# A change to a kernel

A Trainium2 kernel in raw Bass. Each change is traced through the code before it is run; then its result is given, and at the end why.

## The kernel

This version passes the check below. Parts that the changes do not touch are left out, as marked.

~~~python
from contextlib import ExitStack
import numpy as np
import concourse.bass as bass
from concourse import mybir
F32 = mybir.dt.float32
F32R = mybir.dt.float32r
BF16 = mybir.dt.bfloat16
I32 = mybir.dt.int32
ALU = mybir.AluOpType
ACT = mybir.ActivationFunctionType
AXX = mybir.AxisListType.X
P = 128
PREPARE = 6
LN_EPS = 1e-5
NORM_MIN = 1e-12
FREE_SCATTER = 2
FREE_MUL = 2
FREE_DOWN = 3
FREE_ROWS = 2
class Turn:
    def __init__(self, value, least=None):
        self.value = value
        self.fixed = least is None
        self.least = value if least is None else least
    def plus(self, n):
        return Turn(self.value + n, None if self.fixed else self.least + n)
    @property
    def parity(self):
        return self.least % 2
    def count(self, per, more):
        return self.value * per + more
def wait(eng, sem, turn, per, more):
    least = turn.least * per + more
    if turn.fixed and least <= 0:
        return
    assert least > 0
    eng.wait_ge(sem, turn.count(per, more))
class Chain:
    def __init__(self, eng, sem, per):
        self.eng, self.sem, self.per = eng, sem, per
    def begin(self, turn, done=0):
        self.turn, self.n = turn, done
    def link(self, instruction):
        self.n += 1
        instruction.then_inc(self.sem, 1)
        wait(self.eng, self.sem, self.turn, self.per, self.n)
    def end(self):
        assert self.n == self.per, (self.n, self.per)
def build(nc, x_in, w_qkva, gamma_in, router_in, w0_in, w1_in, wo_in, out):
    G, S, D = x_in.shape
    E, _, H = w0_in.shape
    CAP = (2 * S // E + 3) // 4 * 4
    KD = D // P
    TILES = S // P
    HT = TILES // 2
    T = HT * P
    NCH = 3 * D // P
    HC = -(-H // P)
    HLAST = H - (HC - 1) * P
    ROW = D + 4
    GT1, GT2, EX1, TOK = D, D + 1, D + 2, D + 3
    ESLOTS = G * CAP
    NSLOT = E * ESLOTS
    FT = ESLOTS // T
    FJ = T // P
    NTOK = G * S
    WCOL = 2 * KD * P + D
    STAGES = 4
    XSLOTS = 3
    XG = TILES * D
    assert (G, KD, TILES, FT, T, FJ) == (8, 2, 8, 4, 512, 4) and E * 16 <= P
    slots = nc.dram_tensor("slots", [NSLOT + 2 * S, ROW], F32, kind="Internal").ap()
    sums = nc.dram_tensor("sums", [NTOK + T, D], F32, kind="Internal").ap()
    with ExitStack() as ctx:
        def sb(name, shape, dt=F32):
            return ctx.enter_context(nc.sbuf_tensor(name, shape, dt))
        def sem(name):
            return ctx.enter_context(nc.semaphore(name))
# ... lines 79 to 84 left out
        xTlo = sb("xTlo", [P, 2, KD, T], F32R)
        wThi = sb("wThi", [P, KD, 3 * D], F32R)
        wTlo = sb("wTlo", [P, KD, 3 * D], F32R)
        sig = sb("sig", [P, KD, T])
        y = sb("y", [P, 2, KD, T])
        z = sb("z", [P, 2, KD, T])
        x2nT = sb("x2nT", [P, KD, T])
        fill = sb("fill", [P, FJ, ROW])
        whi = sb("whi", [P, HC, WCOL], F32R)
        wlo = sb("wlo", [P, HC, WCOL], F32R)
        stage = sb("stage", [P, STAGES, WCOL])
        hhi = sb("hhi", [P, 3, T], F32R)
        hlo = sb("hlo", [P, 3, T], F32R)
        ident = sb("ident", [P, P])
        before = sb("before", [P, P], BF16)
# ... lines 100 to 123 left out
        dl = sb("dl", [P, TILES, E])
        ex = sb("ex", [P, TILES, E])
        sm = sb("sm", [P, TILES])
        rs = sb("rs", [P, TILES])
        raw = sb("raw", [P, TILES, E])
        eq = sb("eq", [P, TILES, E])
        gate = sb("gate", [P, 2, TILES])
        top = sb("top", [P, 2, TILES])
        mask = sb("mask", [P, 2, TILES, E], BF16)
        cnt1 = sb("cnt1", [P, E])
        pos = sb("pos", [P, 2, TILES, E])
# ... lines 135 to 139 left out
        gslot = sb("gslot", [P, 2, FJ])
        wraw = rows[:, 0].rearrange("p j c -> p (j c)")[:, 0:NCH * D].rearrange("p (c d) -> p c d", c=NCH)
        rows2 = xring[:, 2 * XG:2 * XG + ROWS2].rearrange("p (b j c) -> p b j c", b=2, j=FJ)
        ysb = xring[:, 0:2 * FJ * D].rearrange("p (b j c) -> p b j c", b=2, j=FJ)
        gel = sig
        hf = y[:, 0]
        bank = [ctx.enter_context(nc.psum_tensor(f"bank{i}", [P, 512], F32)) for i in range(8)]
        tA = bank[0:2]
        pa, pkv, pq = bank[2], bank[3], bank[4]
        tC = bank[5:7]
        lg = bank[7][:, 0:TILES * E]
        cum = bank[7][:, 128:128 + 2 * TILES * E]
        tot = bank[7][:, 384:384 + E]
        up = [bank[2:4], bank[5:7]]
        yb = [bank[4], bank[7]]
        x_loaded = [sem(f"x_loaded{h}") for h in range(2)]
        consts_loaded = sem("consts_loaded")
        wq_loaded = sem("wq_loaded")
        consts_made = sem("consts_made")
        fill_made = sem("fill_made")
        fill_id = sem("fill_id")
        prefilled = sem("prefilled")
        sums_tail = sem("sums_tail")
        wq_t = sem("wq_t")
        wq_hi = sem("wq_hi")
        wq_lo = sem("wq_lo")
        consts_raw = sem("consts_raw")
        stats_chain1 = sem("stats_chain1")
        fac_chain1 = sem("fac_chain1")
        stats_chain2 = sem("stats_chain2")
        choose_chain = sem("choose_chain")
# ... lines 171 to 197 left out
        masks = sem("masks")
# ... lines 199 to 204 left out
        w_split0 = sem("w_split0")
# ... lines 206 to 225 left out
        def stand_apart(eng):
            eng.sem_inc(apart[eng], 1)
        def xslot(g, h, j, n=1):
            at = (g.value % XSLOTS) * XG + (h * HT + j) * D
            return xring[:, bass.ds(at, n * D)]
        def pipeline(eng, stage_fn):
            for i in range(-2, 2):
                stage_fn(Turn(i))
            with eng.Fori(2, G - 2, 2) as i:
                stage_fn(Turn(i, 2))
                stage_fn(Turn(i + 1, 3))
            for i in range(G - 2, G + 2):
                stage_fn(Turn(i))
        def live(i, ahead):
            return True if not i.fixed else 0 <= i.value + ahead < G
        def experts(eng, fn):
            with eng.Fori(0, E - 1) as e:
                fn(Turn(e, 0), False)
            fn(Turn(E - 1), True)
        def weight_loads(sync, e, hc):
            n = P if hc < HC - 1 else HLAST
            c = slice(hc * P, hc * P + n)
            s = hc % STAGES
            ev = e.value
            for k, w in enumerate((w0_in, w1_in)):
                src = w[bass.ds(ev, 1), :, c].rearrange("o (k p) h -> p (o k) h", p=P)
                dst = stage[:, s, k * KD * P:(k + 1) * KD * P].rearrange("p (k h) -> p k h", k=KD)[:, :, 0:n]
                sync.dma_start(dst, src).then_inc(w_staged[s], 16)
            sync.dma_start(stage[0:n, s, 2 * KD * P:WCOL],
                           wo_in[bass.ds(ev, 1), c, :].rearrange("o h m -> h (o m)")).then_inc(w_staged[s], 16)
        per_stage = [len(range(s, HC, STAGES)) for s in range(STAGES)]
        first_chunks = {-1: range(0, 2), 0: range(2, 6), 1: range(6, HC)}
        def staged(eng, e, hc):
            s = hc % STAGES
            wait(eng, w_staged[s], e, 48 * per_stage[s], 48 * (hc // STAGES + 1))
        def chunk_before(hc):
            return hc - STAGES if hc >= STAGES else max(c for c in range(HC) if c % STAGES == hc) - HC
        @block.sync
        def _(sync):
            def wait_apart(signal, turn, per, more):
                wait(sync, signal, turn, per, more)
                if not turn.fixed:
                    stand_apart(sync)
            def ring_half(g, h):
                at = (g.value % XSLOTS) * XG + h * HT * D
                return xring[:, bass.ds(at, HT * D)].rearrange("p (j c) -> p j c", j=HT)
            def load_x(g, h):
                if not g.fixed or g.value >= XSLOTS:
                    wait_apart(x1_stored[h], g, 16, -16 * (XSLOTS - 1))
                    wait_apart(norm2, g, 2, -2 * XSLOTS + h + 1)
                wait_apart(x_loaded[h], g, 16, 0)
                sync.dma_start(
                    ring_half(g, h),
                    x_in[bass.ds(g.value, 1), h * T:(h + 1) * T, :].rearrange("o (j p) c -> p (o j) c", p=P),
                ).then_inc(x_loaded[h], 16)
            def store_x1(g, h):
                wait_apart(x1_done, g, 2, h + 1)
                wait_apart(x1_stored[h], g, 16, 0)
                sync.dma_start(
                    sums[0:NTOK, :].rearrange("(g t) c -> g t c", g=G)[bass.ds(g.value, 1), h * T:(h + 1) * T, :]
                    .rearrange("o (j p) c -> p (o j) c", p=P),
                    ring_half(g, h),
                ).then_inc(x1_stored[h], 16)
            load_x(Turn(0), 0)
            sync.dma_start(wraw, w_qkva.rearrange("(c p) d -> p c d", p=P)).then_inc(wq_loaded, 16)
            sync.dma_start(gamma[:, :], gamma_in.rearrange("(k p) -> p k", p=P),
                           allow_slow_non_contiguous=True).then_inc(consts_loaded, 16)
            sync.dma_start(router[:, :, :], router_in.rearrange("(k p) e -> p k e", p=P)).then_inc(consts_loaded, 16)
            load_x(Turn(0), 1)
            load_x(Turn(1), 0)
            load_x(Turn(1), 1)
            for hc in range(STAGES):
                weight_loads(sync, Turn(0), hc)
            sync.wait_ge(fill_made, 1)
            sync.dma_start(sums[NTOK:NTOK + T, :].rearrange("(p j) c -> p j c", p=P),
                           fill[:, :, 0:D]).then_inc(sums_tail, 16)
            for n in range(E * FT):
                sync.dma_start(slots[n * T:(n + 1) * T, :].rearrange("(p j) c -> p j c", p=P),
                               fill[:, :, :]).then_inc(prefilled, 16)
                if n == FT:
                    load_x(Turn(2), 0)
                    load_x(Turn(2), 1)
            def step(i):
                for h in range(2):
                    if not i.fixed or i.value < G + 1:
                        store_x1(i.plus(-1), h)
                    if not i.fixed or i.value + 2 < G:
                        load_x(i.plus(2), h)
            def first_weights(a, b):
                for hc in range(a, b):
                    sync.wait_ge(w_split0, chunk_before(hc) + 1)
                    weight_loads(sync, Turn(0), hc)
            first_weights(STAGES, 2 * STAGES)
            step(Turn(1))
            first_weights(2 * STAGES, HC)
            with sync.Fori(2, G - 2) as i:
                step(Turn(i, 2))
            for i in range(G - 2, G + 1):
                step(Turn(i))
            def load_rows(e, t):
                wait_apart(rows_free, e, FT, t + 1)
                sync.wait_ge(scatter_done, 2 * (t + 1) + FREE_SCATTER)
                src = slots[0:NSLOT, :].rearrange("(e s) c -> e s c", e=E)[bass.ds(e.value, 1), t * T:(t + 1) * T, :]
                sync.dma_start(rows2[:, t % 2], src.rearrange("o (p j) c -> p (o j) c", p=P)).then_inc(
                    rows_loaded[t % 2], 16)
            last_there = G - 1 - (G - 1 - 2) % XSLOTS
            for h in range(2):
                sync.wait_ge(x1_stored[h], 16 * (last_there + 1))
            sync.wait_ge(norm2, 2 * (last_there + 1))
            load_rows(Turn(0), 0)
            sync.wait_ge(w_split0, HC)
            def expert(e, last):
                for t in range(FT):
                    if t < FT - 1:
                        load_rows(e, t + 1)
                    elif not last:
                        load_rows(e.plus(1), 0)
                        for hc in range(HC):
                            wait_apart(w_split, e, HC, HC + chunk_before(hc) + 1)
                            weight_loads(sync, e.plus(1), hc)
                    if last:
                        wait_apart(rows_free, e, FT, t + 1 + FREE_ROWS)
                        a, b = t * NTOK // FT, (t + 1) * NTOK // FT
                        sync.dma_start(out.rearrange("g s c -> (g s) c")[a:b, :].rearrange("(p j) c -> p (j c)", p=P),
                                       sums[a:b, :].rearrange("(p j) c -> p (j c)", p=P)).then_inc(out_stored, 16)
            experts(sync, expert)
            sync.wait_ge(out_stored, 16 * FT)
        @block.gpsimd
        def _(pool):
# ... lines 355 to 359 left out
            pool.affine_select(out=ident[:, :], in_=ident[:, :], compare_op=ALU.not_equal, fill=1.0, base=0,
                               pattern=[[-1, P]], channel_multiplier=1)
            pool.affine_select(out=before[:, :], in_=before[:, :], compare_op=ALU.is_gt, fill=0.0, base=0,
                               pattern=[[1, P]], channel_multiplier=-1)
            pool.memset(nhalf[:, :], -0.5)
            pool.memset(phalf[:, :], 0.5)
            pool.memset(ones[:, :], 1.0)
            pool.memset(fill[:, :, 0:TOK], 0.0)
            pool.iota(fill[:, :, TOK].bitcast(I32), pattern=[[1, FJ]], base=NTOK,
                      channel_multiplier=FJ).then_inc(fill_made, 1)
            pool.iota(rank[:, :], pattern=[[-1, E]], base=E, channel_multiplier=0,
# ... lines 371 to 376 left out
            pool.memset(expert_no[:, :], 0.0).then_inc(consts_made, 1)
            def first_weights(hc):
                pool.wait_ge(w_hi0, hc + 1)
                pool.tensor_tensor(wlo[:, hc, :], stage[:, hc % STAGES, :], whi[:, hc, :].bitcast(F32),
                                   ALU.subtract).then_inc(w_split0, 1)
            def powers1(g, h):
                wait(pool, stats1, g, 2, h + 1)
                pool.tensor_tensor(pw1[:, h, 0, :], ve1[:, h, 0, :], nhalf[:, :], ALU.pow)
                pool.tensor_tensor(pw1[:, h, 1, :], ve1[:, h, 1, :], phalf[:, :], ALU.pow).then_inc(pow1, 1)
            def powers2(g, h):
                wait(pool, stats2, g, 2, h + 1)
                pool.tensor_tensor(sc2[:, h, :], ve2[:, h, :], nhalf[:, :], ALU.pow).then_inc(pow2, 1)
            def scatter(g, k, a, b):
                if k == 0 and a == 0:
                    pool.wait_ge(prefilled, 16 * E * FT)
                    wait(pool, norm2, g, 2, 2)
                    wait(pool, routed, g, 1, 1)
                    stand_apart(pool)
                for t in range(a, b):
                    pool.indirect_dma_start(slots[:, :], bass.IndirectOffsetOnAxis(sloti[:, g.parity, k, t:t + 1], 0),
                                            rows[:, g.parity, t, :], None).then_inc(scattered, 16)
            def end_scatter(g):
                wait(pool, scattered, g, 16 * 2 * TILES, 16 * 2 * TILES)
                pool.sem_inc(scatter_done, 1)
            def step(i):
                S, B, C, Dg = (live(i, n) for n in (2, 0, -1, -2))
                first = first_chunks.get(i.value, ()) if i.fixed else ()
                if Dg:
                    scatter(i.plus(-2), 0, 0, 2)
                if C:
                    powers2(i.plus(-1), 1)
                for hc in first[0:len(first) // 2]:
                    first_weights(hc)
                if Dg:
                    scatter(i.plus(-2), 0, 2, TILES)
                if S:
                    powers1(i.plus(2), 0)
                if Dg:
                    scatter(i.plus(-2), 1, 0, TILES)
                if B:
                    powers2(i, 0)
                if S:
                    powers1(i.plus(2), 1)
                for hc in first[len(first) // 2:]:
                    first_weights(hc)
                if Dg:
                    end_scatter(i.plus(-2))
# ... lines 424 to 427 left out
            def expert(e, last):
                for t in range(FT):
                    wait(pool, y_read, e, FT * FJ, FJ * (t + 1) + FJ)
                    stand_apart(pool)
                    for j in range(FJ):
                        idx = rows2[:, t % 2, j, TOK:TOK + 1].bitcast(I32)
                        pool.indirect_dma_start(sums[:, :], bass.IndirectOffsetOnAxis(idx, 0),
                                                ysb[:, t % 2, j, :], None, compute_op=ALU.add).then_inc(added, 16)
                    wait(pool, added, e, 16 * FJ * FT, 16 * FJ * (t + 1))
                    pool.sem_inc(rows_free, 1)
            experts(pool, expert)
        @block.scalar
        def _(act):
            act.sem_inc(y_read, FJ)
            act.wait_ge(consts_loaded, 32)
            def sigmoid(g, h, ch):
                wait(act, a_done, g, 4, 2 * h + ch + 1)
                act.activation(sig[:, ch, :], pa[:, :], ACT.Sigmoid).then_inc(sig_done, 1)
            def normalise1(g, h):
                wait(act, fac1, g, 2, h + 1)
                wait(act, t1, g, 2, h)
                for j in range(HT):
                    last = act.activation(xn[:, j, :], xslot(g, h, j), ACT.Identity,
                                          bias=nb1[:, h, j:j + 1], scale=sc1[:, h, j:j + 1])
                last.then_inc(norm1, 1)
            def split1(g, h):
                wait(act, t1, g, 2, h + 1)
                for k in range(KD):
                    act.activation(xThi[:, h, k, :], tA[k][:, :], ACT.Copy, scale=gamma[:, k:k + 1]).then_inc(split_hi, 1)
            def normalise2(g, h):
                wait(act, fac2, g, 2, h + 1)
                wait(act, t2, g, 2, h - 1)
                wait(act, scatter_done, g, 1, FREE_SCATTER - 1)
                for j in range(HT):
                    last = act.activation(rows[:, g.parity, h * HT + j, 0:D], xslot(g, h, j), ACT.Identity,
                                          bias=nb2[:, h, j:j + 1], scale=sc2[:, h, j:j + 1])
                last.then_inc(norm2, 1)
            def read_t2(g, h):
                wait(act, t2, g, 2, h + 1)
                wait(act, logits, g, 2, h)
                for k in range(KD):
                    act.activation(x2nT[:, k, :], tC[k][:, :], ACT.Copy).then_inc(x2nT_done, 1)
            def exponent(g):
                wait(act, shifted, g, 1, 1)
                act.activation(ex[:, :, :], dl[:, :, :], ACT.Exp).then_inc(exps, 1)
            act.wait_ge(wq_t, 1)
            for k in range(KD):
                for a, b in ((0, 512), (512, NCH * P)):
                    act.activation(wThi[:, k, a:b], bank[2 * k + a // 512][:, 0:b - a], ACT.Copy).then_inc(wq_hi, 1)
            def first_weights(hc):
                staged(act, Turn(0), hc)
                act.activation(whi[:, hc, :], stage[:, hc % STAGES, :], ACT.Copy).then_inc(w_hi0, 1)
            def step(i):
                A, B, C, Dg = live(i, 1), live(i, 0), live(i, -1), live(i, -2)
                first = first_chunks.get(i.value, ()) if i.fixed else ()
                if Dg:
                    exponent(i.plus(-2))
                if B:
                    sigmoid(i, 0, 0)
                if A:
                    normalise1(i.plus(1), 0)
                for hc in first[0:len(first) // 2]:
                    first_weights(hc)
                if C:
                    normalise2(i.plus(-1), 0)
                if B:
                    sigmoid(i, 0, 1)
                if A:
                    split1(i.plus(1), 0)
                if B:
                    sigmoid(i, 1, 0)
                if C:
                    read_t2(i.plus(-1), 0)
                if A:
                    normalise1(i.plus(1), 1)
                if C:
                    normalise2(i.plus(-1), 1)
                if B:
                    sigmoid(i, 1, 1)
                if C:
                    read_t2(i.plus(-1), 1)
                for hc in first[len(first) // 2:]:
                    first_weights(hc)
                if A:
                    split1(i.plus(1), 1)
            pipeline(act, step)
            def prepare(e, t):
                for k in range(KD):
                    wait(act, ft, e, KD * FT, KD * t + k + 1)
                    act.activation(xThi[:, t % 2, k, :], tA[k][:, :], ACT.Copy).then_inc(fx_hi, 1)
            prepare(Turn(0), 0)
            for h in range(2):
                act.wait_ge(x1_stored[h], 16 * G)
            def next_weights(e, hc):
                staged(act, e.plus(1), hc)
                wait(act, down, e, HC * FT, HC * (FT - 1) + hc + 1 + FREE_DOWN)
                act.activation(whi[:, hc, :], stage[:, hc % STAGES, :], ACT.Copy).then_inc(w_hi, 1)
            def expert(e, last):
                for t in range(FT):
                    fetch = t == FT - 1 and not last
                    for hc in range(HC):
                        n = P if hc < HC - 1 else HLAST
                        c = HC * t + hc
                        wait(act, up0, e, HC * FT, c + 1)
                        act.activation(gel[0:n, hc % 2, :], up[hc % 2][0][0:n, :],
                                       ACT.Gelu_apprx_tanh).then_inc(gelu_done, 1)
                        wait(act, mul_done, e, HC * FT, c + 1 + FREE_MUL)
                        user = c - 3 if hc >= 3 else c - hc - HC + max(q for q in range(HC) if q % 3 == hc)
                        wait(act, down, e, HC * FT, user + 1 + FREE_DOWN)
                        act.activation(hhi[0:n, hc % 3, :], hf[0:n, hc % 2, :], ACT.Copy).then_inc(h_hi, 1)
                        if hc == PREPARE and (t < FT - 1 or not last):
                            prepare(*(e, t + 1) if t < FT - 1 else (e.plus(1), 0))
                        if fetch and hc >= 3:
                            next_weights(e, hc - 3)
                    wait(act, down, e, HC * FT, HC * (t + 1) + FREE_DOWN)
                    wait(act, gate_done, e, FT, t + 1)
                    wait(act, rows_free, e, FT, t + 1)
                    for j in range(FJ):
                        act.activation(ysb[:, t % 2, j, :], yb[j // 2][:, (j % 2) * D:(j % 2 + 1) * D], ACT.Copy,
                                       scale=gslot[:, t % 2, j:j + 1]).then_inc(y_read, 1)
                    if fetch:
                        for hc in range(HC - 3, HC):
                            next_weights(e, hc)
            experts(act, expert)
        @block.vector
        def _(dve):
            dve.sem_inc(w_split, HC)
            dve.sem_inc(mul_done, FREE_MUL)
            dve.wait_ge(consts_loaded, 32)
            dve.wait_ge(consts_made, 1)
            in_stats1 = Chain(dve, stats_chain1, 4)
            in_fac1 = Chain(dve, fac_chain1, 8)
            in_stats2 = Chain(dve, stats_chain2, 4)
            in_choose = Chain(dve, choose_chain, 14)
            in_place = Chain(dve, place_chain, 9)
            in_gate = Chain(dve, gate_chain, FT + 1)
            def statistics1(g, h):
# ... lines 565 to 574 left out
                dve.tensor_scalar(ve1[:, h, 0, :], mv1[:, h, :, 1], LN_EPS, None, ALU.add)
                dve.tensor_scalar(ve1[:, h, 1, :], mv1[:, h, :, 1], float(D), None, ALU.mult).then_inc(stats1, 1)
            def factors1(g, h):
                wait(dve, pow1, g, 2, h + 1)
                in_fac1.begin(g, 4 * h)
                in_fac1.link(dve.tensor_tensor(nrm[:, :], pw1[:, h, 0, :], pw1[:, h, 1, :], ALU.mult))
                in_fac1.link(dve.tensor_scalar(rec[:, :], nrm[:, :], NORM_MIN, None, ALU.max))
                in_fac1.link(dve.reciprocal(rec[:, :], rec[:, :]))
                in_fac1.link(dve.scalar_tensor_tensor(out=sc1[:, h, :], in0=pw1[:, h, 0, :], scalar=float(D) ** 0.5,
                                                      in1=rec[:, :], op0=ALU.mult, op1=ALU.mult))
                dve.scalar_tensor_tensor(out=nb1[:, h, :], in0=mv1[:, h, :, 0], scalar=-1.0, in1=sc1[:, h, :],
                                         op0=ALU.mult, op1=ALU.mult).then_inc(fac1, 1)
            def split1(g, h):
                for k in range(KD):
                    wait(dve, split_hi, g, 4, 2 * h + k + 1)
                    dve.scalar_tensor_tensor(out=xTlo[:, h, k, :], in0=tA[k][:, :], scalar=gamma[:, k:k + 1],
                                             in1=xThi[:, h, k, :].bitcast(F32), op0=ALU.mult,
                                             op1=ALU.subtract).then_inc(split_lo, 1)
            def recurrence(g, h, ch):
                n = 2 * h + ch + 1
                wait(dve, sig_done, g, 4, n)
                wait(dve, kv_done, g, 4, n)
                dve.tensor_tensor_scan(y[:, h, ch, :], sig[:, ch, :], pkv[:, :],
                                       0.0 if h == 0 else y[:, 0, ch, T - 1:T], ALU.mult, ALU.add).then_inc(scan_done, 1)
                wait(dve, scan_done, g, 4, n)
                wait(dve, q_done, g, 4, n)
                wait(dve, back, g, 2, h - 1)
                dve.tensor_tensor(z[:, h, ch, :], pq[:, :], y[:, h, ch, :], ALU.mult).then_inc(z_done, 1)
            def residual(g, h):
                wait(dve, back, g, 2, h + 1)
                for m in range(HT // 2):
                    at = xslot(g, h, 2 * m, 2)
                    last = dve.tensor_tensor(at, at, tC[m][:, :], ALU.add)
                last.then_inc(x1_done, 1)
            def statistics2(g, h):
                wait(dve, x1_done, g, 2, h + 1)
                stand_apart(dve)
                in_stats2.begin(g, 2 * h)
                for j in range(HT):
                    last = dve.bn_stats(st2[:, h, j, :], xslot(g, h, j))
                in_stats2.link(last)
                stand_apart(dve)
                for j in range(HT):
                    last = dve.bn_aggr(mv2[:, h, j, :], st2[:, h, j, :])
                in_stats2.link(last)
                dve.tensor_scalar(ve2[:, h, :], mv2[:, h, :, 1], LN_EPS, None, ALU.add).then_inc(stats2, 1)
            def factors2(g, h):
                wait(dve, pow2, g, 2, h + 1)
                dve.scalar_tensor_tensor(out=nb2[:, h, :], in0=mv2[:, h, :, 0], scalar=-1.0, in1=sc2[:, h, :],
                                         op0=ALU.mult, op1=ALU.mult).then_inc(fac2, 1)
            def over_experts(ap):
                return ap.unsqueeze(2).to_broadcast([P, TILES, E])
            lg3 = lg.rearrange("p (t e) -> p t e", e=E)
            cum4 = cum.rearrange("p (k t e) -> p k t e", k=2, e=E)
            ranks = rank[:, :].unsqueeze(1).to_broadcast([P, TILES, E])
            def shift(g):
                wait(dve, logits, g, 2, 2)
                in_choose.begin(g)
                in_choose.link(dve.reduce_max(mx[:, :], lg3, AXX))
                dve.tensor_tensor(dl[:, :, :], lg3, over_experts(mx[:, :]), ALU.subtract).then_inc(shifted, 1)
            def choose(g):
                wait(dve, exps, g, 1, 1)
                link = in_choose.link
                link(dve.reduce_sum(sm[:, :], ex[:, :, :], AXX))
                link(dve.reciprocal(rs[:, :], sm[:, :]))
                link(dve.tensor_tensor(raw[:, :, :], ex[:, :, :], over_experts(rs[:, :]), ALU.mult))
                for k in range(2):
                    p = raw if k == 0 else ex
                    link(dve.reduce_max(gate[:, k, :], p[:, :, :], AXX))
                    link(dve.tensor_tensor(eq[:, :, :], p[:, :, :], over_experts(gate[:, k, :]), ALU.is_equal))
                    link(dve.tensor_tensor(dl[:, :, :], eq[:, :, :], ranks, ALU.mult))
                    link(dve.reduce_max(top[:, k, :], dl[:, :, :], AXX))
                    ins = dve.tensor_tensor(mask[:, k, :, :], dl[:, :, :], over_experts(top[:, k, :]), ALU.is_equal)
                    if k == 0:
                        link(ins)
                        link(dve.scalar_tensor_tensor(
                            out=ex[:, :, :].rearrange("p t e -> p (t e)"),
                            in0=mask[:, 0, :, :].rearrange("p t e -> p (t e)"), scalar=0.0,
                            in1=raw[:, :, :].rearrange("p t e -> p (t e)"), op0=ALU.is_equal, op1=ALU.mult))
                    else:
                        ins.then_inc(masks, 1)
                in_choose.end()
            def place(g):
                wait(dve, counted, g, 1, 1)
                in_place.begin(g)
                link = in_place.link
                link(dve.tensor_scalar(cnt1[:, :], tot, float(CAP), None, ALU.min))
                dve.tensor_tensor(pos[:, 0, :, :], cum4[:, 0], mask[:, 0, :, :], ALU.mult)
                link(dve.tensor_tensor(pos[:, 1, :, :], cum4[:, 1],
                                       cnt1[:, :].unsqueeze(1).to_broadcast([P, TILES, E]), ALU.add))
                link(dve.tensor_tensor(pos[:, 1, :, :], pos[:, 1, :, :], mask[:, 1, :, :], ALU.mult))
                link(dve.reduce_sum(psel[:, :, :].rearrange("p k t -> p (k t)"),
                                    pos[:, :, :, :].rearrange("p k t e -> p (k t) e"), AXX))
                flat = [a[:, :, :].rearrange("p k t -> p (k t)")
                        for a in (psel, gate, keep, top, slotf, sloti[:, g.parity])]
                psel2, gate2, keep2, top2, slotf2, sloti2 = flat
                row = rows[:, g.parity]
                dve.scalar_tensor_tensor(out=keep2, in0=psel2, scalar=float(CAP), in1=gate2,
                                         op0=ALU.is_lt, op1=ALU.mult)
                link(dve.scalar_tensor_tensor(out=slotf2, in0=top2, scalar=-float(ESLOTS), in1=psel2,
                                              op0=ALU.mult, op1=ALU.add))
                link(dve.scalar_tensor_tensor(out=slotf2, in0=slotf2, scalar=slotbase[:, :], in1=dump[:, :],
                                              op0=ALU.add, op1=ALU.subtract))
                link(dve.scalar_tensor_tensor(out=slotf2, in0=keep2, scalar=0.0, in1=slotf2,
                                              op0=ALU.not_equal, op1=ALU.mult))
                wait(dve, scatter_done, g, 1, FREE_SCATTER - 1)
                dve.tensor_tensor(sloti2, slotf2, dump[:, :], ALU.add)
                dve.tensor_copy(row[:, :, GT1:GT2 + 1], keep[:, :, :].rearrange("p k t -> p t k"))
                dve.tensor_scalar(row[:, :, EX1], top[:, 0, :], -1.0, float(E), ALU.mult, ALU.add)
                dve.tensor_copy(row[:, :, TOK].bitcast(I32), tokid[:, :]).then_inc(routed, 1)
                wait(dve, routed, g, 1, 1)
                link(dve.tensor_scalar(slotbase[:, :], slotbase[:, :], float(CAP), None, ALU.add))
                link(dve.tensor_scalar(tokid[:, :], tokid[:, :], float(S), None, ALU.add))
                in_place.end()
            for k in range(KD):
                for m, (a, b) in enumerate(((0, 512), (512, NCH * P))):
                    dve.wait_ge(wq_hi, 2 * k + m + 1)
                    dve.tensor_tensor(wTlo[:, k, a:b], bank[2 * k + m][:, 0:b - a],
                                      wThi[:, k, a:b].bitcast(F32), ALU.subtract).then_inc(wq_lo, 1)
            def step(i):
                S, A, B, C, Dg = (live(i, n) for n in (2, 1, 0, -1, -2))
                if Dg:
                    shift(i.plus(-2))
                if A:
                    factors1(i.plus(1), 0)
                if C:
                    residual(i.plus(-1), 0)
                if B:
                    recurrence(i, 0, 0)
                if C:
                    statistics2(i.plus(-1), 0)
                if Dg:
                    choose(i.plus(-2))
                if C:
                    factors2(i.plus(-1), 0)
                if B:
                    recurrence(i, 0, 1)
                if C:
                    residual(i.plus(-1), 1)
                if Dg:
                    place(i.plus(-2))
                if C:
                    statistics2(i.plus(-1), 1)
                if A:
                    split1(i.plus(1), 0)
                    factors1(i.plus(1), 1)
                if B:
                    recurrence(i, 1, 0)
                if C:
                    factors2(i.plus(-1), 1)
                if S:
                    statistics1(i.plus(2), 0)
                if B:
                    recurrence(i, 1, 1)
                if S:
                    statistics1(i.plus(2), 1)
                if A:
                    split1(i.plus(1), 1)
            pipeline(dve, step)
            def prepare(e, t):
                p = t % 2
                wait(dve, rows_loaded[p], e, 16 * FT // 2, 16 * (t // 2 + 1))
                dve.scalar_tensor_tensor(out=gsel[:, 0, :], in0=rows2[:, p, :, EX1], scalar=expert_no[:, :],
                                         in1=rows2[:, p, :, GT1], op0=ALU.is_equal, op1=ALU.mult)
                in_gate.begin(e, t)
                in_gate.link(dve.scalar_tensor_tensor(out=gsel[:, 1, :], in0=rows2[:, p, :, EX1],
                                                      scalar=expert_no[:, :], in1=rows2[:, p, :, GT2],
                                                      op0=ALU.not_equal, op1=ALU.mult))
                dve.tensor_tensor(gslot[:, p, :], gsel[:, 0, :], gsel[:, 1, :], ALU.add).then_inc(gate_done, 1)
                for k in range(KD):
                    wait(dve, fx_hi, e, KD * FT, KD * t + k + 1)
                    dve.tensor_tensor(xTlo[:, p, k, :], tA[k][:, :], xThi[:, p, k, :].bitcast(F32),
                                      ALU.subtract).then_inc(fx_lo, 1)
            prepare(Turn(0), 0)
            def next_weights(e, hc):
                wait(dve, w_hi, e, HC, hc + 1)
                dve.tensor_tensor(wlo[:, hc, :], stage[:, hc % STAGES, :], whi[:, hc, :].bitcast(F32),
                                  ALU.subtract).then_inc(w_split, 1)
            def expert(e, last):
                for t in range(FT):
                    fetch = t == FT - 1 and not last
                    for hc in range(HC):
# ... lines 757 to 760 left out
                        dve.tensor_tensor(hf[0:n, hc % 2, :], up[hc % 2][1][0:n, :], gel[0:n, hc % 2, :],
                                          ALU.mult).then_inc(mul_done, 1)
                        wait(dve, h_hi, e, HC * FT, c + 1)
                        dve.tensor_tensor(hlo[0:n, hc % 3, :], hf[0:n, hc % 2, :], hhi[0:n, hc % 3, :].bitcast(F32),
                                          ALU.subtract).then_inc(h_lo, 1)
                        if hc == PREPARE and t < FT - 1:
                            prepare(e, t + 1)
# ... lines 768 to 778 left out
        def _(pe):
# ... lines 780 to 782 left out
            PARTS = ((0, 0), (0, 1), (1, 0))
# ... lines 784 to 796 left out
            def transpose1(g, h):
                wait(pe, norm1, g, 2, h + 1)
                wait(pe, split_lo, g, 4, 2 * h)
                for j in range(HT):
                    for k in range(KD):
                        last = pe.transpose(tA[k][:, j * P:(j + 1) * P], xn[:, j, k * P:(k + 1) * P], ident[:, :])
                last.then_inc(t1, 1)
            def transpose_back(g, h):
                wait(pe, z_done, g, 4, 2 * h + 2)
                if h == 0:
                    wait(pe, x2nT_done, g, 4, 0)
                else:
                    wait(pe, x1_done, g, 2, 1)
                for j in range(HT):
                    for k in range(KD):
                        at = (j % 2) * D + k * P
                        last = pe.transpose(tC[j // 2][:, at:at + P], z[:, h, k, j * P:(j + 1) * P], ident[:, :])
                last.then_inc(back, 1)
            def transpose2(g, h):
                wait(pe, norm2, g, 2, h + 1)
                if h == 0:
                    wait(pe, x1_done, g, 2, 2)
                else:
                    wait(pe, x2nT_done, g, 4, 2)
                for j in range(HT):
                    for k in range(KD):
                        last = pe.transpose(tC[k][:, j * P:(j + 1) * P], rows[:, g.parity, h * HT + j, k * P:(k + 1) * P], ident[:, :])
                last.then_inc(t2, 1)
            def route(g, h):
                wait(pe, x2nT_done, g, 4, 2 * h + 2)
                if h == 0:
                    wait(pe, routed, g, 1, 0)
                for j in range(HT):
                    for k in range(KD):
                        at = (h * HT + j) * E
                        last = pe.matmul(lg[:, at:at + E], x2nT[:, k, j * P:(j + 1) * P], router[:, k, :],
                                         start=k == 0, stop=k == KD - 1)
                last.then_inc(logits, 1)
            def count(g):
                wait(pe, masks, g, 1, 1)
                cum4 = cum.rearrange("p (k t e) -> p k t e", k=2, e=E)
                for t in range(TILES):
                    pe.matmul(cum4[:, :, t, :], before[:, :], mask[:, :, t, :], start=True, stop=t == 0)
                    for u in range(t):
                        pe.matmul(cum4[:, :, t, :], ones[:, :], mask[:, :, u, :], start=False, stop=u == t - 1)
                for t in range(TILES):
                    last = pe.matmul(tot, ones[:, :], mask[:, 0, t, :], start=t == 0, stop=t == TILES - 1)
                last.then_inc(counted, 1)
            pe.wait_ge(wq_loaded, 16)
            for k in range(KD):
                for c in range(NCH):
                    last = pe.transpose(bank[2 * k + c // 4][:, (c % 4) * P:(c % 4 + 1) * P],
                                        wraw[:, c, k * P:(k + 1) * P], ident[:, :])
            last.then_inc(wq_t, 1)
            pe.wait_ge(wq_lo, 2 * KD)
            def step(i):
                A, B, C, Dg = live(i, 1), live(i, 0), live(i, -1), live(i, -2)
                if C:
                    transpose_back(i.plus(-1), 0)
                if B:
                    projection(i, 0, 0)
                if C:
                    transpose_back(i.plus(-1), 1)
                if B:
                    projection(i, 0, 1)
                if A:
                    transpose1(i.plus(1), 0)
                if Dg:
                    count(i.plus(-2))
                if C:
                    transpose2(i.plus(-1), 0)
                if B:
                    projection(i, 1, 0)
                if C:
                    route(i.plus(-1), 0)
                if B:
                    projection(i, 1, 1)
                if C:
                    transpose2(i.plus(-1), 1)
                if A:
                    transpose1(i.plus(1), 1)
                if C:
                    route(i.plus(-1), 1)
            pipeline(pe, step)
            def prepare(e, t):
                p = t % 2
                wait(pe, rows_loaded[p], e, 16 * FT // 2, 16 * (t // 2 + 1))
                for k in range(KD):
                    for j in range(FJ):
                        last = pe.transpose(tA[k][:, j * P:(j + 1) * P], rows2[:, p, j, k * P:(k + 1) * P], ident[:, :])
                    last.then_inc(ft, 1)
            prepare(Turn(0), 0)
            pe.wait_ge(w_split0, HC)
            pe.wait_ge(z_done, 4 * G)
            pe.wait_ge(x2nT_done, 4 * G)
# ... lines 892 to 922 left out
            def expert(e, last):
                for t in range(FT):
                    for hc in range(HC):
                        up_chunk(e, t, hc)
                        if hc == PREPARE and (t < FT - 1 or not last):
                            prepare(*(e, t + 1) if t < FT - 1 else (e.plus(1), 0))
                        if hc >= 2:
                            down_chunk(e, t, hc - 2)
                    for hc in range(HC - 2, HC):
                        down_chunk(e, t, hc)
            experts(pe, expert)
    return nc
_INS = ["L0_attn_x", "L0_attn_w_qkva", "L0_attn_gamma", "L0_ffn_router_w", "L0_ffn_w0_kernel", "L0_ffn_w1_kernel",
        "L0_ffn_wo_kernel"]
def kernel(**inputs):
# ... lines 938 to 943 left out
    for name in _INS:
        a = _np.ascontiguousarray(inputs[name])
        arrays[f"in_{name}"] = a
        args.append(nc.dram_tensor(f"in_{name}", a.shape, _mybir.dt.from_np(a.dtype), kind="ExternalInput").ap())
    out = nc.dram_tensor("out_0", arrays["in_L0_attn_x"].shape, F32, kind="ExternalOutput").ap()
# ... lines 949 to 952 left out
~~~

## The check

Each version is built for the chip and then run in the instruction-level simulator with its race detector on. The run must end, and the outputs must be finite and agree with the reference within bounds. A version can fail by a data race, a semaphore race, a deadlock, NaN or inf, wrong values, a read of memory that it has not written, or a refusal by the build. The simulator fills memory that was never written with NaN and refuses most reads of bytes that still belong to an earlier tile.

## Change 1, to the kernel above

~~~diff
--- before.py
+++ after.py
@@ -63,6 +63,7 @@
     NSLOT = E * ESLOTS
     FT = ESLOTS // T
     FJ = T // P
+    BATCH = 2
     NTOK = G * S
     WCOL = 2 * KD * P + D
     STAGES = 4
@@ -158,7 +159,7 @@
         consts_made = sem("consts_made")
         fill_made = sem("fill_made")
         fill_id = sem("fill_id")
-        prefilled = sem("prefilled")
+        prefilled = [sem(f"prefilled{i}") for i in range(2)]
         sums_tail = sem("sums_tail")
         wq_t = sem("wq_t")
         wq_hi = sem("wq_hi")
@@ -286,11 +287,22 @@
                     .rearrange("o (j p) c -> p (o j) c", p=P),
                     ring_half(g, h),
                 ).then_inc(x1_stored[h], 16)
+            def first_weights(a, b):
+                for hc in range(a, b):
+                    sync.wait_ge(w_split0, chunk_before(hc) + 1)
+                    weight_loads(sync, Turn(0), hc)
+            def empty_slots(a, b):
+                for n in range(a, b):
+                    if n >= 2:
+                        sync.wait_ge(prefilled[n % 2], 16 * BATCH * (n // 2))
+                    for m in range(n * BATCH, (n + 1) * BATCH):
+                        sync.dma_start(slots[m * T:(m + 1) * T, :].rearrange("(p j) c -> p j c", p=P),
+                                       fill[:, :, :]).then_inc(prefilled[n % 2], 16)
             load_x(Turn(0), 0)
-            sync.dma_start(wraw, w_qkva.rearrange("(c p) d -> p c d", p=P)).then_inc(wq_loaded, 16)
             sync.dma_start(gamma[:, :], gamma_in.rearrange("(k p) -> p k", p=P),
                            allow_slow_non_contiguous=True).then_inc(consts_loaded, 16)
             sync.dma_start(router[:, :, :], router_in.rearrange("(k p) e -> p k e", p=P)).then_inc(consts_loaded, 16)
+            sync.dma_start(wraw, w_qkva.rearrange("(c p) d -> p c d", p=P)).then_inc(wq_loaded, 16)
             load_x(Turn(0), 1)
             load_x(Turn(1), 0)
             load_x(Turn(1), 1)
@@ -299,25 +311,22 @@
             sync.wait_ge(fill_made, 1)
             sync.dma_start(sums[NTOK:NTOK + T, :].rearrange("(p j) c -> p j c", p=P),
                            fill[:, :, 0:D]).then_inc(sums_tail, 16)
-            for n in range(E * FT):
-                sync.dma_start(slots[n * T:(n + 1) * T, :].rearrange("(p j) c -> p j c", p=P),
-                               fill[:, :, :]).then_inc(prefilled, 16)
-                if n == FT:
-                    load_x(Turn(2), 0)
-                    load_x(Turn(2), 1)
+            load_x(Turn(2), 0)
+            load_x(Turn(2), 1)
+            empty_slots(0, 3)
+            first_weights(STAGES, STAGES + 2)
+            empty_slots(3, 5)
+            first_weights(STAGES + 2, 2 * STAGES)
             def step(i):
                 for h in range(2):
                     if not i.fixed or i.value < G + 1:
                         store_x1(i.plus(-1), h)
                     if not i.fixed or i.value + 2 < G:
                         load_x(i.plus(2), h)
-            def first_weights(a, b):
-                for hc in range(a, b):
-                    sync.wait_ge(w_split0, chunk_before(hc) + 1)
-                    weight_loads(sync, Turn(0), hc)
-            first_weights(STAGES, 2 * STAGES)
+            empty_slots(5, 8)
             step(Turn(1))
             first_weights(2 * STAGES, HC)
+            empty_slots(8, E * FT // BATCH)
             with sync.Fori(2, G - 2) as i:
                 step(Turn(i, 2))
             for i in range(G - 2, G + 1):
@@ -388,7 +397,8 @@
                 pool.tensor_tensor(sc2[:, h, :], ve2[:, h, :], nhalf[:, :], ALU.pow).then_inc(pow2, 1)
             def scatter(g, k, a, b):
                 if k == 0 and a == 0:
-                    pool.wait_ge(prefilled, 16 * E * FT)
+                    for filled in prefilled:
+                        pool.wait_ge(filled, 16 * E * FT // 2)
                     wait(pool, norm2, g, 2, 2)
                     wait(pool, routed, g, 1, 1)
                     stand_apart(pool)
@@ -470,10 +480,12 @@
             def exponent(g):
                 wait(act, shifted, g, 1, 1)
                 act.activation(ex[:, :, :], dl[:, :, :], ACT.Exp).then_inc(exps, 1)
-            act.wait_ge(wq_t, 1)
-            for k in range(KD):
-                for a, b in ((0, 512), (512, NCH * P)):
-                    act.activation(wThi[:, k, a:b], bank[2 * k + a // 512][:, 0:b - a], ACT.Copy).then_inc(wq_hi, 1)
+            def projection_weights():
+                act.wait_ge(wq_t, 1)
+                for k in range(KD):
+                    for a, b in ((0, 512), (512, NCH * P)):
+                        act.activation(wThi[:, k, a:b], bank[2 + 2 * k + a // 512][:, 0:b - a],
+                                       ACT.Copy).then_inc(wq_hi, 1)
             def first_weights(hc):
                 staged(act, Turn(0), hc)
                 act.activation(whi[:, hc, :], stage[:, hc % STAGES, :], ACT.Copy).then_inc(w_hi0, 1)
@@ -486,6 +498,8 @@
                     sigmoid(i, 0, 0)
                 if A:
                     normalise1(i.plus(1), 0)
+                if i.fixed and i.value == -1:
+                    projection_weights()
                 for hc in first[0:len(first) // 2]:
                     first_weights(hc)
                 if C:
@@ -539,15 +553,15 @@
                             prepare(*(e, t + 1) if t < FT - 1 else (e.plus(1), 0))
                         if fetch and hc >= 3:
                             next_weights(e, hc - 3)
+                    if fetch:
+                        for hc in range(HC - 3, HC):
+                            next_weights(e, hc)
                     wait(act, down, e, HC * FT, HC * (t + 1) + FREE_DOWN)
                     wait(act, gate_done, e, FT, t + 1)
                     wait(act, rows_free, e, FT, t + 1)
                     for j in range(FJ):
                         act.activation(ysb[:, t % 2, j, :], yb[j // 2][:, (j % 2) * D:(j % 2 + 1) * D], ACT.Copy,
                                        scale=gslot[:, t % 2, j:j + 1]).then_inc(y_read, 1)
-                    if fetch:
-                        for hc in range(HC - 3, HC):
-                            next_weights(e, hc)
             experts(act, expert)
         @block.vector
         def _(dve):
@@ -632,28 +646,29 @@
                 in_choose.begin(g)
                 in_choose.link(dve.reduce_max(mx[:, :], lg3, AXX))
                 dve.tensor_tensor(dl[:, :, :], lg3, over_experts(mx[:, :]), ALU.subtract).then_inc(shifted, 1)
-            def choose(g):
+            def softmax(g):
                 wait(dve, exps, g, 1, 1)
                 link = in_choose.link
                 link(dve.reduce_sum(sm[:, :], ex[:, :, :], AXX))
                 link(dve.reciprocal(rs[:, :], sm[:, :]))
                 link(dve.tensor_tensor(raw[:, :, :], ex[:, :, :], over_experts(rs[:, :]), ALU.mult))
-                for k in range(2):
-                    p = raw if k == 0 else ex
-                    link(dve.reduce_max(gate[:, k, :], p[:, :, :], AXX))
-                    link(dve.tensor_tensor(eq[:, :, :], p[:, :, :], over_experts(gate[:, k, :]), ALU.is_equal))
-                    link(dve.tensor_tensor(dl[:, :, :], eq[:, :, :], ranks, ALU.mult))
-                    link(dve.reduce_max(top[:, k, :], dl[:, :, :], AXX))
-                    ins = dve.tensor_tensor(mask[:, k, :, :], dl[:, :, :], over_experts(top[:, k, :]), ALU.is_equal)
-                    if k == 0:
-                        link(ins)
-                        link(dve.scalar_tensor_tensor(
-                            out=ex[:, :, :].rearrange("p t e -> p (t e)"),
-                            in0=mask[:, 0, :, :].rearrange("p t e -> p (t e)"), scalar=0.0,
-                            in1=raw[:, :, :].rearrange("p t e -> p (t e)"), op0=ALU.is_equal, op1=ALU.mult))
-                    else:
-                        ins.then_inc(masks, 1)
-                in_choose.end()
+            def choose(g, k):
+                link = in_choose.link
+                p = raw if k == 0 else ex
+                link(dve.reduce_max(gate[:, k, :], p[:, :, :], AXX))
+                link(dve.tensor_tensor(eq[:, :, :], p[:, :, :], over_experts(gate[:, k, :]), ALU.is_equal))
+                link(dve.tensor_tensor(dl[:, :, :], eq[:, :, :], ranks, ALU.mult))
+                link(dve.reduce_max(top[:, k, :], dl[:, :, :], AXX))
+                ins = dve.tensor_tensor(mask[:, k, :, :], dl[:, :, :], over_experts(top[:, k, :]), ALU.is_equal)
+                if k == 0:
+                    link(ins)
+                    link(dve.scalar_tensor_tensor(
+                        out=ex[:, :, :].rearrange("p t e -> p (t e)"),
+                        in0=mask[:, 0, :, :].rearrange("p t e -> p (t e)"), scalar=0.0,
+                        in1=raw[:, :, :].rearrange("p t e -> p (t e)"), op0=ALU.is_equal, op1=ALU.mult))
+                else:
+                    ins.then_inc(masks, 1)
+                    in_choose.end()
             def place(g):
                 wait(dve, counted, g, 1, 1)
                 in_place.begin(g)
@@ -686,11 +701,12 @@
                 link(dve.tensor_scalar(slotbase[:, :], slotbase[:, :], float(CAP), None, ALU.add))
                 link(dve.tensor_scalar(tokid[:, :], tokid[:, :], float(S), None, ALU.add))
                 in_place.end()
-            for k in range(KD):
-                for m, (a, b) in enumerate(((0, 512), (512, NCH * P))):
-                    dve.wait_ge(wq_hi, 2 * k + m + 1)
-                    dve.tensor_tensor(wTlo[:, k, a:b], bank[2 * k + m][:, 0:b - a],
-                                      wThi[:, k, a:b].bitcast(F32), ALU.subtract).then_inc(wq_lo, 1)
+            def projection_weights():
+                for k in range(KD):
+                    for m, (a, b) in enumerate(((0, 512), (512, NCH * P))):
+                        dve.wait_ge(wq_hi, 2 * k + m + 1)
+                        dve.tensor_tensor(wTlo[:, k, a:b], bank[2 + 2 * k + m][:, 0:b - a],
+                                          wThi[:, k, a:b].bitcast(F32), ALU.subtract).then_inc(wq_lo, 1)
             def step(i):
                 S, A, B, C, Dg = (live(i, n) for n in (2, 1, 0, -1, -2))
                 if Dg:
@@ -704,9 +720,12 @@
                 if C:
                     statistics2(i.plus(-1), 0)
                 if Dg:
-                    choose(i.plus(-2))
+                    softmax(i.plus(-2))
+                    choose(i.plus(-2), 0)
                 if C:
                     factors2(i.plus(-1), 0)
+                if Dg:
+                    choose(i.plus(-2), 1)
                 if B:
                     recurrence(i, 0, 1)
                 if C:
@@ -716,6 +735,8 @@
                 if C:
                     statistics2(i.plus(-1), 1)
                 if A:
+                    if i.fixed and i.value == -1:
+                        projection_weights()
                     split1(i.plus(1), 0)
                     factors1(i.plus(1), 1)
                 if B:
@@ -845,12 +866,13 @@
             pe.wait_ge(wq_loaded, 16)
             for k in range(KD):
                 for c in range(NCH):
-                    last = pe.transpose(bank[2 * k + c // 4][:, (c % 4) * P:(c % 4 + 1) * P],
+                    last = pe.transpose(bank[2 + 2 * k + c // 4][:, (c % 4) * P:(c % 4 + 1) * P],
                                         wraw[:, c, k * P:(k + 1) * P], ident[:, :])
             last.then_inc(wq_t, 1)
-            pe.wait_ge(wq_lo, 2 * KD)
             def step(i):
                 A, B, C, Dg = live(i, 1), live(i, 0), live(i, -1), live(i, -2)
+                if i.fixed and i.value == 0:
+                    pe.wait_ge(wq_lo, 2 * KD)
                 if C:
                     transpose_back(i.plus(-1), 0)
                 if B:
~~~

### Trace

1. Hunks in order.
 - `BATCH = 2`. `prefilled` becomes a list of two semaphores.
 - Sync: `first_weights` and a new `empty_slots` are defined early. The `wraw` load goes behind `gamma` and `router`, `load_x(Turn(2), …)` goes before the slot fills, and the fills are cut into four groups.
 - Pool: `scatter` waits on both `prefilled` semaphores.
 - Scalar: `projection_weights` runs inside step -1 and reads `bank[2..5]`. The last three `next_weights` move ahead of the `ysb` evacuation.
 - Vector: `choose` splits into `softmax`, `choose(g, 0)` and `choose(g, 1)`, with `factors2` between the two choices. `projection_weights` moves to step -1.
 - Tensor: the weight transposes write `bank[2..5]`, and the `wq_lo` wait moves to step 0.

2. Sizes. The assert gives G=8, TILES=8 and T=512, so S=1024. FT=4 makes ESLOTS 2048 and CAP 256, so E=8. E*FT is 32 fills in 16 batches. The groups 0–2, 3–4, 5–7 and 8–15 cover every batch once. The last m is 31, which ends at row 16384 = NSLOT, so the access stays in bounds.

3. Can a `prefilled` wait be met by the wrong increments? Batch n waits for `16 * BATCH * (n // 2)`. For n=2 that is 32 on semaphore 0, exactly the two DMAs of batch 0. For n=3 it is 32 on semaphore 1. For n=8 it is 128, the four even batches 0, 2, 4, 6. For n=15 it is 224, the seven odd ones before it. Each wait asks for the full sum issued so far on its semaphore, so no later DMA can supply part of it. The Trainium skill's DMA page warns that an intermediate value tells nothing when in-flight DMAs share a semaphore. Here only complete totals are awaited.

4. Does the pool wait for all fills? Each semaphore receives 8 batches × 2 × 16 = 256, and `16 * E * FT // 2` is 256. Both are awaited before the scatter writes `slots`. The fills touch disjoint rows and only read `fill`, after `fill_made`.

5. Can sync block for ever before the fills end? `first_weights(4, 6)` needs `w_split0` at 1 and 2, which are chunks 0 and 1 on the pool in step -1. Those need x(0), x(1), stage chunks 0 and 1, `gamma`, `router` and `wraw`, all issued earlier. `first_weights(6, 8)` needs 3 and 4, chunks 2 and 3 in the first half of pool step 0. On ACT these follow `sigmoid(0,0,0)` and `normalise1(1,0)`, which need nothing further from sync.

6. The end of pool step 0 waits for `stats1` of g=2. x(2) is now issued before any fill. Its only waits are x_loaded[h] ≥ 32, met by the loads of x(0) and x(1). `powers2(0, 0)` needs vector step 1 up to `statistics2(0, 0)`, which needs no sync work beyond x(2) and chunks 4 and 5. Chunks 4 and 5 were loaded in step 5.

7. `step(Turn(1))` on sync needs x1(0) and `norm2` at 1 and 2. ACT step 1 runs its first-half chunks, starting at 6, ahead of `normalise2(0, 0)`. H is not printed. The half of `range(6, HC)` reached there would have to lie in chunks 6 and 7, or need a load issued after `step(Turn(1))`. That relation is old: chunks 4–7 precede `step(Turn(1))` and 8 onward follow it in both versions. The question therefore closes on the unchanged order of those two calls.

8. `empty_slots(8, 16)` follows `first_weights(2 * STAGES, HC)`. Its waits concern earlier fills only. The pool first needs the fills in `scatter(0)`, pool step 2. The weight loads before it need splits from pool steps 0 and 1, which contain no scatter. No cycle arises, and `step(2)` on sync comes after all the fills.

9. `wraw` lies in `rows[:, 0]`. The first later writer is `normalise2(0, 0)` in ACT step 1, after ACT itself waited on `wq_t` in step -1. `place(0)` on vector comes after its `wq_hi` waits, which follow `wq_t`. Both writers are ordered after the PE reads.

10. PSUM. `bank[2 + 2 * k + c // 4]` gives banks 2, 3 for k=0 and 4, 5 for k=1, the same indices in the ACT and vector readers. `pa`, `pkv`, `pq` are 2–4 and `tC[0]` is 5. Before step 0, PE issues only `transpose1(0, …)`, into banks 0 and 1. `if i.fixed and i.value == 0: pe.wait_ge(wq_lo, 2 * KD)` precedes the first projection, and `transpose_back` to bank 5 starts in step 1. ACT reads a bank, then vector reads it after `wq_hi`, while ACT is on another bank. No collision follows.

11. Does removing the early `wq_lo` wait expose `transpose1`? Banks 0 and 1 no longer hold weights, `xn` is awaited through `norm1`, and `ident` was already used by the weight transposes. On PE `wThi` and `wTlo` are read only by projections, behind `wq_lo` = 4; each `wq_lo` increment follows its `wq_hi`.

12. Deadlock in step -1? Vector runs `factors1(0, 0)`, then waits on `wq_hi`. ACT runs `normalise1(0, 0)`, which needs exactly that `fac1`, then waits on `wq_t`. PE's weight transposes come first in its stream. Then `split1` on both engines waits on `t1`, which PE produces after `norm1`. The order is acyclic. ACT's first chunk 0 follows `projection_weights`, so the pool is merely later.

13. Chain count for choosing: `shift` 1, `softmax` 3, `choose(g, 0)` 4 + 2 = 6, `choose(g, 1)` 4. The total is 14, matching `Chain(dve, choose_chain, 14)`. `end` runs only for k=1. `factors2` uses no part of this chain and writes only `nb2`, so the state carries across. `ex`, rewritten by the last linked instruction of k=0, is awaited before k=1 reads it.

14. `factors2(i-1, 0)` now precedes `masks(i-2)`. Its `pow2` comes from pool step i-1, whose scatter is of g=i-3 and needs `routed(i-3)`, set in vector step i-1. `stats2(i-1, 0)` is produced earlier in vector step i. None of this needs `masks(i-2)`, so no cycle.

15. ACT expert tail. `next_weights` keeps its own `wait(act, down, e, HC * FT, HC * (FT - 1) + hc + 1 + FREE_DOWN)`; for hc=HC-1 this equals the following `down` wait at t=3. So `whi` is not overwritten under a PE read. Its loads depend on `w_split` of the chunk four earlier and on `load_rows(e+1, 0)`, with threshold 4e+5. If `rows_free` starts at FREE_ROWS, this is three finished tiles of e and not the fourth; that initial increment is in a left-out line.

16. That threshold matters, since ACT now needs weights before reading t=3's `y`. The printed last expert waits `t + 1 + FREE_ROWS` for finished tile t, and ACT waits only t+1 before reusing a `ysb` slot, so the offset of 2 is supported. The y reads of t=0..2 are already issued. The vector tail (partly left out) needs only `w_hi` for a split in the printed `next_weights`. PE's `down_chunk` is partly left out and is unchanged.

17. Operands remain legal: ACT and vector read PSUM and write SBUF as before, with the same dtypes and shapes.

18. No fault was found. The riskiest new access is the weight transpose into banks 2–5 next to later projections and `tC`; `pe.wait_ge(wq_lo, 2 * KD)` in step 0 closes it. The next risk is the moved `next_weights`, guarded by its own `down` wait. The forecast is that the version passes.

Verdict before the run: it passes the check (chance of passing: 85 in 100).

### Result

The version passed the check.

## Why change 1 passed

A near version failed with a semaphore race:

~~~text
SemaphoreRace: SP (I-84) waits for semaphore $107 prefilled >= 16, which can be met by SP (I-79) (incremented it to 16) and also by SP (I-82) (incremented it to 64): on hardware the wait may pass after either.
~~~

From that version to this one:

~~~diff
--- before.py
+++ after.py
@@ -64,4 +64,5 @@
     FT = ESLOTS // T
     FJ = T // P
+    BATCH = 2
     NTOK = G * S
     WCOL = 2 * KD * P + D
@@ -159,5 +160,5 @@
         fill_made = sem("fill_made")
         fill_id = sem("fill_id")
-        prefilled = sem("prefilled")
+        prefilled = [sem(f"prefilled{i}") for i in range(2)]
         sums_tail = sem("sums_tail")
         wq_t = sem("wq_t")
@@ -293,9 +294,9 @@
             def empty_slots(a, b):
                 for n in range(a, b):
-                    if n >= IN_FLIGHT:
-                        sync.wait_ge(prefilled, 16 * (n - IN_FLIGHT + 1))
-                    sync.dma_start(slots[n * T:(n + 1) * T, :].rearrange("(p j) c -> p j c", p=P),
-                                   fill[:, :, :]).then_inc(prefilled, 16)
-            IN_FLIGHT = 4
+                    if n >= 2:
+                        sync.wait_ge(prefilled[n % 2], 16 * BATCH * (n // 2))
+                    for m in range(n * BATCH, (n + 1) * BATCH):
+                        sync.dma_start(slots[m * T:(m + 1) * T, :].rearrange("(p j) c -> p j c", p=P),
+                                       fill[:, :, :]).then_inc(prefilled[n % 2], 16)
             load_x(Turn(0), 0)
             sync.dma_start(gamma[:, :], gamma_in.rearrange("(k p) -> p k", p=P),
@@ -313,7 +314,7 @@
             load_x(Turn(2), 0)
             load_x(Turn(2), 1)
-            empty_slots(0, 8)
+            empty_slots(0, 3)
             first_weights(STAGES, STAGES + 2)
-            empty_slots(8, 12)
+            empty_slots(3, 5)
             first_weights(STAGES + 2, 2 * STAGES)
             def step(i):
@@ -323,8 +324,8 @@
                     if not i.fixed or i.value + 2 < G:
                         load_x(i.plus(2), h)
-            empty_slots(12, 20)
+            empty_slots(5, 8)
             step(Turn(1))
             first_weights(2 * STAGES, HC)
-            empty_slots(20, E * FT)
+            empty_slots(8, E * FT // BATCH)
             with sync.Fori(2, G - 2) as i:
                 step(Turn(i, 2))
@@ -397,5 +398,6 @@
             def scatter(g, k, a, b):
                 if k == 0 and a == 0:
-                    pool.wait_ge(prefilled, 16 * E * FT)
+                    for filled in prefilled:
+                        pool.wait_ge(filled, 16 * E * FT // 2)
                     wait(pool, norm2, g, 2, 2)
                     wait(pool, routed, g, 1, 1)
~~~

The riskiest place is the wait between slot fills on the sync queue. Fills in flight share a semaphore and no wait orders their increments. The near version waited `prefilled >= 16 * (n - IN_FLIGHT + 1)` with four fills outstanding. At n=4 that asks for 16 when 64 could arrive. The message says so: the wait "can be met by SP (I-79)" or "also by SP (I-82) (incremented it to 64)", likely the first and fourth fills. The rule comes from the message. The Trainium skill's DMA page supports it: two DMAs in flight on one semaphore can fill each other's count, so a partial value does not name which has landed.

Here `if n >= 2: sync.wait_ge(prefilled[n % 2], 16 * BATCH * (n // 2))` asks for everything issued so far on that semaphore: 32 at n=2 and n=3, 128 at n=8, 224 at n=15. The next batch on that semaphore is issued only after the wait, so just one set of increments can meet it. The pool's `pool.wait_ge(filled, 16 * E * FT // 2)` asks for 256, the full total of each of the two. The kernel before the change had only one wait on `prefilled`, the pool's for all 32 fills, likewise a full total.

The trace in hindsight. The forecast was right. Step 3 decided it: it tested the sync queue's waits on `prefilled` for a full total, and recounting gives the same 32, 128 and 224. Step 4's 256 also holds. Step 12 is loose: only ACT's `split1` waits on `t1`; the vector `split1` waits on `split_hi`, which ACT raises after that wait, so the order it states still holds. Step 7 closed on "the unchanged order of those two calls", with HC not printed; steps 15 and 16 inferred the `rows_free` start, whose own line is left out, from printed waits. The pass settles, for the simulator, the doubts about deadlock in those steps, the moved weight transposes in banks 2 to 5 and the earlier `next_weights`; their behaviour on a chip is not run.

To carry over. When DMAs are throttled in flight by a counted semaphore, check that each wait asks for the whole sum issued so far on that semaphore, or that each increment it leaves out is ordered after those it counts, so that no later transfer can supply part of the count.
